# A change to a kernel

A Trainium2 kernel in Tile for eight cores. Each change is traced through the code before it is run; then its result is given, and at the end why.

## The inputs

From the reference program:

~~~python
kernel_name = 'mk_xattn_ffn_d1_seqx_r8_d7d099'
_drawn_inputs = setup_float32
def setup_float32(seed: int=0):
    np.random.seed(seed)
    _w = jnp.asarray
    def _rec_inputs():
        import jax
        import jax.numpy as jnp
        _rk = jax.random.key(0)
        x = 7.22e-05 + 1 * jax.random.normal(jax.random.fold_in(_rk, 1), (64, 64, 256), jnp.float32)
        _lenS = 64 - jax.random.randint(jax.random.fold_in(_rk, 7), (64,), 0, max(1, 64 // 4) + 1, jnp.int32)
        _lenS2 = 64 - jax.random.randint(jax.random.fold_in(_rk, 8), (64,), 0, max(1, 64 // 4) + 1, jnp.int32)
        _ctx_512P = jax.random.normal(jax.random.fold_in(_rk, 11), (64, 16, 64), jnp.float32)
        _ctx_512c = jax.random.dirichlet(jax.random.fold_in(_rk, 511), 0.3 * jnp.ones((16,), jnp.float32), (64, 64))
        _ctx_512t = jnp.einsum('bsk,bkd->bsd', _ctx_512c, _ctx_512P)
        _ctx_512t = _ctx_512t * jax.lax.rsqrt(jnp.mean(jnp.square(_ctx_512t)) + 1e-12) * 0.953939
        ctx_512 = -0.000514642 + 1.00011 * (_ctx_512t + 0.3 * jax.random.normal(jax.random.fold_in(_rk, 611), (64, 64, 64), jnp.float32))
        return (x, ctx_512)
    x, ctx_512 = _rec_inputs()
    def _L0_xattn_setup():
        import jax, jax.numpy as jnp
        import numpy as np
        B, S, E = (2, 256, 256)
        QH, KVH = (32, 8)
        D = E // QH
        G = QH // KVH
        DROPOUT = 1.0
        key = jax.random.key(0)
        k1, k2, k3 = jax.random.split(key, 3)
        q = jax.random.normal(k1, (B, S, E), dtype=jnp.float32)
        k = jax.random.normal(k2, (B, S, E // G), dtype=jnp.float32)
        v = jax.random.normal(k3, (B, S, E // G), dtype=jnp.float32)
        return {'q': q, 'k': k, 'v': v}
    _L0_xattn_all = _L0_xattn_setup()
    _L0_xattn_in = {k: v for k, v in _L0_xattn_all.items() if k in ()}
    del _L0_xattn_all
    def _L0_ffn_setup():
        import jax, jax.numpy as jnp
        import numpy as np
        HIDDEN = 256
        INTER = 96
        N_EXPERTS = 32
        TOP_K = 8
        key = jax.random.key(0)
        k = jax.random.split(key, 5)
        s = 1.0 / np.sqrt(HIDDEN)
        return {'hidden_states': jax.random.normal(k[0], (1, 128, HIDDEN), jnp.float32), 'gate_w': jax.random.normal(k[1], (HIDDEN, N_EXPERTS), jnp.float32) * s, 'w_gate': jax.random.normal(k[2], (N_EXPERTS, HIDDEN, INTER), jnp.float32) * s, 'w_up': jax.random.normal(k[3], (N_EXPERTS, HIDDEN, INTER), jnp.float32) * s, 'w_down': jax.random.normal(k[4], (N_EXPERTS, INTER, HIDDEN), jnp.float32) * (1.0 / np.sqrt(INTER))}
    _L0_ffn_all = _L0_ffn_setup()
    _L0_ffn_in = {k: v for k, v in _L0_ffn_all.items() if k in ('gate_w', 'w_gate', 'w_up', 'w_down')}
    del _L0_ffn_all
    return {'x': x, 'ctx_512': ctx_512, 'L0_ffn_gate_w': _L0_ffn_in['gate_w'], 'L0_ffn_w_gate': _L0_ffn_in['w_gate'], 'L0_ffn_w_up': _L0_ffn_in['w_up'], 'L0_ffn_w_down': _L0_ffn_in['w_down']}
def setup_float32(seed=0):
    import zlib
    import numpy as np
    out = dict(_drawn_inputs(seed))
    spreads = {}
    factors = {}
    for name, (base, spread) in spreads.items():
        noise = np.random.default_rng([zlib.crc32(name.encode()), seed]).standard_normal(out[name].shape)
        drawn = base * np.exp(spread * noise) if base else spread * noise
        out[name] = jnp.asarray(drawn.astype(out[name].dtype))
    for name, factor in factors.items():
        out[name] = (out[name] * factor).astype(out[name].dtype)
    return out
def setup_inputs():
    return {k: jnp.asarray(v).astype(jnp.bfloat16) for k, v in setup_float32(0).items()}
~~~

## The kernel

This version passes the check below.

~~~python
import numpy as np
import ml_dtypes
import concourse.bass as bass
from concourse import mybir
F32 = mybir.dt.float32
BF16 = mybir.dt.bfloat16
ALU = mybir.AluOpType
ACTF = mybir.ActivationFunctionType
AX = mybir.AxisListType
ENG = mybir.EngineType
NC = 8
NT = 4
E = 32
CAP = 2048
SCALE = 1.0 / float(np.sqrt(8.0))
def input_shard_spec():
    ax = ("core_a", "core_b", "hbm")
    return {
        "L0_ffn_w_gate": (ax, None, None),
        "L0_ffn_w_up": (ax, None, None),
        "L0_ffn_w_down": (ax, None, None),
    }
def _consts():
    ident = np.eye(128, dtype=np.float32)
    upper = np.triu(np.ones((128, 128), np.float32), 1)
    ones = np.ones((128, 128), np.float32)
    mall = np.zeros((128, 128), np.float32)
    mall[::16, :] = 1.0
    before = np.zeros((128, 8), np.float32)
    for r in range(8):
        before[16 * r, r + 1:] = 1.0
    id32 = np.tile(np.eye(32, dtype=np.float32), (4, 1))
    a = np.concatenate([ident, id32, upper, ones, mall, before], 1)
    return a.astype(ml_dtypes.bfloat16)
ORDER = """
czm_0:V czm_1:V vbm:G sel:A bn_0:V cz_1:G cz_0:V ag_0:V cz_3:V K_0:P:0 pw_0:G Ke_0:A selw:G xn_0:V
L_0:P:1 Le_0:A rl_0:G bn_1:V S_0:P:2:3:4:5 ag_1:V bn_2:V pw_1:G K_1:P:6 Sr_0_0:V ws_0:G Sr_0_3:V
Ke_1:A xn_1:G Sr_0_2:V Sr_0_1:V rl_1:G L_1:P:7 Le_1:A nr_0:V vbc:G cz_2:V mt_0:P:0 S_1:P:1:2:5:6
bn_3:V me_0:A ag_3:V T_0:P:4:3:7:0 Sr_1_1:V rl_2:G ag_2:V Sr_1_2:V ws_1:G X_0_0:A pw_2:G Sr_1_3:V
X_0_1:A V_0_0:P:2 K_2:P:5 Sr_1_0:V xn_2:G X_0_2:A V_0_1:P nr_1:V X_0_3:A V_0_2:P mt_1:P:4 ws_2:G
me_1:A pw_3:G V_0_3:P Ke_2:A L_2:P:6 rc_0:V T_1:P:3:1:7:0 at_0:V Le_2:A xo_0:V S_2:P:4:5:2:6 X_1_0:A
b2_0:V X_1_1:A a2_0:V K_3:P:3 xn_3:V p2_0:G Sr_2_3:V X_1_2:A L_3:P:1 ws_3:G x2_0:V X_1_3:A V_1_0:P:6
V_1_1:P Sr_2_0:V Le_3:A y_0:P:7 V_1_2:P V_1_3:P ye_0:A Sr_2_1:V Ke_3:A Lg_0:P:0 G_0_0:P:1 mx_0:V
nb_0:V mr_0:V G_0_1:P:4 rc_1:V th_0:A a_0_0:A ne_0:V wo_0:G G_0_2:P:7 wi_0:V U_0_0:P:5 wk_0:V
Sr_2_2:V wt_0:G U_0_1:P:3 at_1:V a_0_1:A nr_2:V wr_0:G h_0_0:V xo_1:G mt_2:P:0 wp_0:P:2 U_0_2:P:1
h_0_1:V wx_0:A a_0_2:A mpid:G wb_0:P:6:4 b2_1:V me_2:A we_0_1:A T_2:P:5:2:3:7 a2_1:V h_0_2:V p2_1:G
we_0_0:A W_0_0:V S_3:P:0:4:1:6 x2_1:G Sr_3_3:V Sr_3_0:V W_0_1:G y_1:P:6 Sr_3_2:V ye_1:A G_0_3:P:0
Sr_3_1:V Lg_1:P:6 U_0_3:P:1 a_0_3:A mx_1:V nr_3:V mr_1:V nb_1:V mt_3:P:4 h_0_3:V th_1:A me_3:A
wo_1:G ne_1:V wi_1:V T_3:P:0:4:1:6 W_0_2:V wk_1:V W_0_3:V wt_1:G X_3_0:A wr_1:G X_3_1:A D_0_0:P:0
X_3_2:A D_0_1:P V_3_0:P:4 X_3_3:A G_1_2:P:1 V_3_1:P V_3_2:P a_1_2:A V_3_3:P D_0_2:P rc_3:V G_1_1:P:6
at_3:V xo_3:V G_0_5:P:4 a_1_1:A b2_3:V G_1_0:P:1 a_0_5:A a2_3:V U_1_1:P:6 p2_3:G a_1_0:A U_0_5:P:4
X_2_0:A h_1_1:V x2_3:G U_1_2:P:1 h_0_5:V D_0_3:P h_1_2:V U_1_0:P:6 X_2_1:A c_0:P:4 y_3:P:5 h_1_0:V
G_1_3:P:1 cc_0:A X_2_2:A cs_0:G W_0_5:V V_2_0:P:2 ye_3:A V_2_1:P wp_1:P:4 X_2_3:A V_2_2:P G_0_4:P:6
wx_1:A V_2_3:P Lg_3:P:3 a_0_4:A G_3_1:P:5 rc_2:V at_2:V U_0_4:P:7 mx_3:V xo_2:V G_1_5:P:4 b2_2:V
G_1_4:P:2 a_3_1:A mr_3:V a2_2:V h_0_4:V U_1_3:P:6 a_1_3:A p2_2:G nb_3:V a_1_5:A U_3_1:P:5 W_0_4:V
x2_2:V a_1_4:A U_1_4:P:7 h_3_1:V y_2:P:1 wb_1:P:4:2 h_1_3:V ye_2:A D_0_4:P we_1_0:A h_1_4:V Lg_2:P:5
D_0_5:P th_3:A we_1_1:A mx_2:V wo_3:G ne_3:V U_1_5:P:1 W_1_2:G mr_2:V nb_2:V W_1_0:V c_2:P:6 ne_2:V
G_3_3:P:4 wi_3:V h_1_5:V U_3_3:P:7 a_3_3:A W_1_1:V c_1:P:3 D_1_0:P:2 cc_2:A wk_3:V th_2:A h_3_3:V
cc_1:A wo_2:G D_1_1:P cs_1:G W_1_3:V cs_2:G wt_3:G D_1_2:P wi_2:V W_1_4:V D_1_3:P W_1_5:V D_1_4:P
do_0:V wk_2:V D_1_5:P wt_2:G G_2_1:P:1 G_3_5:P:4 U_3_5:P:6 a_3_5:A G_3_4:P:5 a_2_1:A h_3_5:V
U_2_1:P:3 a_3_4:A U_3_4:P:7 h_2_1:V G_2_2:P:0 h_3_4:V po_3:P:4 a_2_2:A po_2:P:1 pf_3:V U_2_2:P:6
pf_2:V wr_3:G do_1:V wr_2:G G_3_2:P:5 sd_0:G h_2_2:V sd_1:G G_3_0:P:3 a_3_2:A wp_3:P:7 U_3_2:P:4
wx_3:A a_3_0:A U_3_0:P:0 h_3_2:V wp_2:P:1 wb_3:P:2:6 h_3_0:V wx_2:A G_2_3:P:5 we_3_0:A G_2_0:P:7
we_3_1:A W_3_0:V wb_2:P:3:4 a_2_0:A U_2_0:P:1 W_3_1:V W_3_3:G W_3_4:V we_2_0:A D_3_0:P:0 W_3_2:V
we_2_1:A h_2_0:V D_3_1:P a_2_3:A D_3_2:P W_2_0:V W_2_2:V U_2_3:P:2 W_3_5:G D_2_0:P:6 h_2_3:V D_3_3:P
W_2_3:V G_2_5:P:7 W_2_1:V U_2_5:P:3 a_2_5:A G_2_4:P:4 h_2_5:V D_2_1:P a_2_4:A U_2_4:P:1 W_2_5:G
D_2_2:P h_2_4:V D_3_4:P W_2_4:V D_2_3:P D_2_4:P D_2_5:P D_3_5:P do_2:V do_3:V sd_2:G sd_3:G
"""
def kernel(tc, ins, outs):
    nc = tc.nc
    x, ctx = ins["x"], ins["ctx_512"]
    gw_d, wg_d, wu_d, wd_d = (ins["L0_ffn_gate_w"], ins["L0_ffn_w_gate"],
                              ins["L0_ffn_w_up"], ins["L0_ffn_w_down"])
    out = outs[0]
    cdram = nc.inline_tensor(_consts(), name="kconsts")
    groups = [list(range(8))]
    with (
        tc.sbuf_pool(name="big", bufs=1) as big,
        tc.sbuf_pool(name="work", bufs=2) as work,
        tc.sbuf_pool(name="st", bufs=4) as st,
        tc.psum_pool(name="ps", bufs=1) as ps,
    ):
        xs = big.tile([128, NT, 256], BF16, name="xs")
        cs = big.tile([128, NT, 64], BF16, name="cs")
        csx = big.tile([128, NT, 64], BF16, name="csx")
        NCON = 128 + 32 + 384 + 8
        con = big.tile([128, NCON], BF16, name="con")
        ident = con[:, 0:128]
        id32 = con[:, 128:160]
        upper = con[:, 160:288]
        ones = con[:, 288:416]
        mall = con[:, 416:544]
        before = con[:, 544:552]
        selh = big.tile([128, 16, 128], BF16, name="selh")
        selw = big.tile([128, NC, 128], BF16, name="selw")
        gw = big.tile([128, 2, E], BF16, name="gw")
        wgr = big.tile([128, 4, 2, 96], BF16, name="wgr")
        wur = big.tile([128, 4, 2, 96], BF16, name="wur")
        wds = big.tile([128, 3, 256], BF16, name="wds")
        snd = [big.tile([128, 2, 2, 128], BF16, name=f"snd{m}") for m in range(3)]
        wgu = [big.tile([128, NC, 2, 2, 128], BF16, name=f"wgu{m}") for m in range(3)]
        wd = big.tile([128, NC, 3, 256], BF16, name="wd")
        cz = big.tile([128, 4, NT, 8, 4, 8], BF16, name="cz")
        vb = big.tile([128, 8, 8, 2, 9], BF16, name="vb")
        mhalf = big.tile([128, 1], F32, name="mhalf")
        mone = big.tile([128, 1], F32, name="mone")
        mpid = big.tile([128, 128], BF16, name="mpid")
        x1 = big.tile([128, NT, 256], F32, name="x1")
        xT = big.tile([128, 2, 512], BF16, name="xT")
        h = big.tile([128, 3, NC, 512], BF16, name="h")
        wbc = big.tile([128, NC, 512], BF16, name="wbc")
        mk = big.tile([128, NT, E], BF16, name="mk")
        wgt = big.tile([128, NT, E], F32, name="wgt")
        fin = [big.tile([128, NC, 256], BF16, name=f"fin{t}") for t in range(NT)]
        rcnt = [big.tile([128, E], BF16, name=f"rcnt{i}") for i in range(3)]
        nc.scalar.dma_start(out=con[:], in_=cdram[:, :])
        nc.scalar.preload_act_table(ACTF.Exp)
        pid_sp = nc.sync.partition_id()
        me = bass.ds(pid_sp, 1)
        xv = x[:, :, :].rearrange("(t r two) s f -> r (two s) t f", t=NT, two=2)
        cvw = ctx[:, :, :].rearrange("(t r two) s f -> r (two s) t f", t=NT, two=2)
        cvv = ctx[:, :, :].rearrange("(t r two) s f -> r two s t f", t=NT, two=2)
        nc.sync.dma_start(out=xs[:, 0:1], in_=xv[me, :, 0:1, :].rearrange("a p t f -> (a p) t f"))
        nc.sync.dma_start(out=cs[:], in_=cvw[me].rearrange("a p t f -> (a p) t f"))
        nc.sync.dma_start(out=wgr[:].rearrange("p e j i -> p e (j i)"),
                          in_=wg_d[:, :, :].rearrange("e (p j) i -> p e (j i)", j=2))
        nc.sync.dma_start(out=wur[:].rearrange("p e j i -> p e (j i)"),
                          in_=wu_d[:, :, :].rearrange("e (p j) i -> p e (j i)", j=2))
        nc.sync.dma_start(out=xs[:, 1:4], in_=xv[me, :, 1:4, :].rearrange("a p t f -> (a p) t f"))
        for b in range(2):
            nc.sync.dma_start(out=csx[64 - 64 * b:128 - 64 * b], in_=cvv[me, b].rearrange("a s t f -> (a s) t f"))
        nc.sync.dma_start(out=gw[:], in_=gw_d[:, :].rearrange("(p j) e -> p j e", j=2))
        for el in range(4):
            nc.sync.dma_start(out=wds[32 * el:32 * el + 32],
                              in_=wd_d[:, :, :].rearrange("el (m i) h -> el i m h", m=3)[el])
        with (
            tc.collective(replica_groups=groups, sems=11,
                          shared_outs=[w[:] for w in wgu] + [wd[:]] + [f[:] for f in fin] + [r[:] for r in rcnt]) as cc,
            tc.manual_schedule(engines={ENG.PE, ENG.DVE, ENG.Activation, ENG.Pool}),
        ):
            sem = list(cc.sems)
            A = [dict() for _ in range(NT)]
            on, cur = {}, [[]]
            def send(dst, src, pat):
                s = sem.pop(0)
                inc = cc.remote_dma_broadcast_einops(dst, src, remote_sem=s, repeat=pat)
                cc.wait_inc(s, inc, acquire=[dst])
            def bank(dt=F32):
                return ps.tile([128, 512 if dt == F32 else 1024], dt, name="bk", tag=f"bk{cur[0].pop(0)}")
            def engine(name):
                return nc.gpsimd if on[name] == "G" else nc.vector
            def tok(t):
                return slice(128 * t, 128 * t + 128)
            def o_czm(i):
                nc.vector.memset(cz[:, :, 0:1] if i == 0 else cz[:, :, 1:4], 0.0)
            def o_vbm():
                nc.gpsimd.memset(mhalf[:], -0.5)
                nc.gpsimd.memset(mone[:], -1.0)
                nc.gpsimd.memset(vb[:], 0.0)
                nc.gpsimd.memset(vb[0:64, :, :, 0, 8:9], 1.0)
                nc.gpsimd.memset(vb[64:128, :, :, 1, 8:9], 1.0)
            def o_sel():
                nc.scalar.copy(selh[:].rearrange("p h (a n) -> p (h a) n", a=2),
                               id32.unsqueeze(2).broadcast_to([128, 32, 64]))
            def o_selw():
                nc.gpsimd.tensor_copy(selw[:].rearrange("p q (e i) -> p (q e) i", e=4),
                                      id32.unsqueeze(2).broadcast_to([128, 32, 32]))
            def o_mpid():
                pidp = nc.gpsimd.partition_id()
                nc.gpsimd.tensor_copy(mpid[:], before[:, bass.ds(pidp, 1)].broadcast_to([128, 128]))
            def o_vbc():
                vv = vb[:].rearrange("p (t b) k g n -> p t b k g n", b=2)
                for k in range(2):
                    pp = slice(64 * k, 64 * k + 64)
                    for b in range(2):
                        src = cs if b == k else csx
                        nc.gpsimd.tensor_copy(vv[pp, :, b, :, k, 0:8], src[pp].rearrange("p t (k d) -> p t k d", k=8))
            def o_rl(m):
                for k, raw in ((0, wgr), (1, wur)):
                    nc.gpsimd.tensor_copy(snd[m][:, k].rearrange("p j (e i) -> p j e i", e=4),
                                          raw[:, :, :, 32 * m:32 * m + 32].rearrange("p e j i -> p j e i"))
            def o_ws(m):
                if m < 3:
                    send(wgu[m][:], snd[m][:], "R p k j c -> S p R k j c")
                else:
                    send(wd[:], wds[:], "R p m h -> S p R m h")
            def o_cz(t):
                for g in range(4):
                    engine(f"cz_{t}").tensor_copy(cz[:, g, t, :, g, :], cs[:, t, :].rearrange("p (k d) -> p k d", k=8))
            def o_K(t):
                kps = A[t]["k"] = bank(BF16)
                kv = kps[:].rearrange("p (c b g n) -> p c b g n", c=2, b=2, g=4)
                for c in range(2):
                    for g in range(4):
                        nc.tensor.transpose(kv[:, c, :, g, :],
                                            cz[:, g, t, 4 * c:4 * c + 4].rearrange("p k g d -> p (k g d)"), ident)
            def o_Ke(t):
                KB = A[t]["KB"] = big.tile([128, 2, 2, 4, 64], BF16, name=f"KB{t}")
                nc.scalar.copy(KB[:].rearrange("p c b g n -> p (c b g n)"), A[t]["k"][:])
            def stats(t, key, src):
                s6 = st.tile([128, 6], F32, name="s6")
                nc.vector.bn_stats(s6[:], src)
                A[t][key] = s6
            def aggr(t, key):
                mv = st.tile([128, 2], F32, name="mv")
                nc.vector.bn_aggr(mv[:], A[t][key][:])
                A[t][key] = mv
            def rstd(t, key):
                rs = st.tile([128, 1], F32, name="rs")
                nc.gpsimd.tensor_scalar(out=rs[:], in0=A[t][key][:, 1:2], scalar1=1e-5, scalar2=None, op0=ALU.add)
                nc.gpsimd.tensor_tensor(out=rs[:], in0=rs[:], in1=mhalf[:], op=ALU.pow)
                A[t][key] = (A[t][key], rs)
            def apply(eng, t, key, dst, src):
                mv, rs = A[t][key]
                eng.tensor_scalar(out=dst, in0=src, scalar1=mv[:, 0:1], scalar2=rs[:],
                                  op0=ALU.subtract, op1=ALU.mult)
            def o_bn(t):
                stats(t, "s", xs[:, t, :])
            def o_ag(t):
                aggr(t, "s")
            def o_pw(t):
                rstd(t, "s")
            def o_xn(t):
                xn = A[t]["xn"] = work.tile([128, 256], BF16, name="xn")
                apply(engine(f"xn_{t}"), t, "s", xn[:], xs[:, t, :])
            def o_L(t):
                qps = A[t]["l"] = bank(BF16)
                for c in range(2):
                    nc.tensor.transpose(qps[:, c * 128:c * 128 + 128], A[t]["xn"][:, c * 128:c * 128 + 128], ident)
            def o_Le(t):
                qT = A[t]["qT"] = big.tile([128, 2, 128], BF16, name=f"qT{t}")
                nc.scalar.copy(qT[:].rearrange("p c n -> p (c n)"), A[t]["l"][:, 0:256])
            def o_S(t):
                qT, KB = A[t]["qT"], A[t]["KB"]
                sc = A[t]["sc"] = [bank() for r in range(4)]
                for c in range(2):
                    for b in range(2):
                        for r in range(4):
                            rr = slice(32 * r, 32 * r + 32)
                            nc.tensor.matmul(sc[r][64 * b:64 * b + 64, 256 * c:256 * c + 256],
                                             lhsT=qT[rr, c, 64 * b:64 * b + 64],
                                             rhs=KB[rr, c, b].rearrange("p g n -> p (g n)"),
                                             start=True, stop=True, tile_position=(32 * r, 64 * b))
                A[t]["nm"] = work.tile([128, 2, 4, 4], BF16, name="nm")
            def o_Sr(t, r):
                nc.vector.tensor_reduce(out=A[t]["nm"][:, :, r, :],
                                        in_=A[t]["sc"][r][:].rearrange("p (c g n) -> p c g n", c=2, g=4),
                                        axis=AX.X, op=ALU.max, negate=True)
            def o_nr(t):
                nmr = A[t]["nmr"] = work.tile([128, 4, 32], BF16, name="nmr")
                nc.vector.tensor_copy(nmr[:], A[t]["nm"][:].rearrange("p c r g -> p (c r g)").unsqueeze(1).broadcast_to([128, 4, 32]))
            def o_mt(t):
                mps = A[t]["m"] = bank(BF16)
                nc.tensor.transpose(mps[:, 0:128], A[t]["nmr"][:].rearrange("p r h -> p (r h)"), ident)
            def o_me(t):
                mT = A[t]["mT"] = work.tile([128, 128], BF16, name="mT")
                nc.scalar.copy(mT[:], A[t]["m"][:, 0:128])
            def o_T(t):
                qT, KB, mT = A[t]["qT"], A[t]["KB"], A[t]["mT"]
                sb = A[t]["sb"] = [bank() for r in range(4)]
                for b in range(2):
                    for c in range(2):
                        for j in range(2):
                            o = ((b * 2 + c) * 2 + j) * 64
                            for r in range(4):
                                rr = slice(32 * r, 32 * r + 32)
                                nc.tensor.matmul(sb[r][:, o:o + 64],
                                                 lhsT=KB[rr, c, b, 2 * j:2 * j + 2, :].rearrange("p g n -> p (g n)"),
                                                 rhs=qT[rr, c, 64 * b:64 * b + 64], start=True, stop=False,
                                                 tile_position=(32 * r, 0))
                            for r in range(4):
                                rr = slice(32 * r, 32 * r + 32)
                                nc.tensor.matmul(sb[r][:, o:o + 64], lhsT=selh[rr, 8 * c + 2 * r + j, :],
                                                 rhs=mT[rr, 64 * b:64 * b + 64], start=False, stop=True,
                                                 tile_position=(32 * r, 0))
                A[t]["P"] = []
            def o_X(t, r):
                pr = work.tile([128, 2, 2, 2, 64], BF16, name=f"P{r}")
                nc.scalar.activation(pr[:].rearrange("p b c j n -> p (b c j n)"), A[t]["sb"][r][:], ACTF.Exp, scale=SCALE)
                A[t]["P"].append(pr)
            def o_V(t, r):
                if r == 0:
                    A[t]["av"] = bank()
                avv = A[t]["av"][:, 0:288].rearrange("p (h n) -> p h n", n=18)
                for c in range(2):
                    for j in range(2):
                        for b in range(2):
                            nc.tensor.matmul(avv[64 * b:64 * b + 64, 8 * c + 2 * r + j, :],
                                             lhsT=A[t]["P"][r][:, b, c, j, :],
                                             rhs=vb[:, 2 * t + b, 4 * c + r].rearrange("p g n -> p (g n)"),
                                             start=True, stop=True, tile_position=(0, 64 * b))
            def avh(t):
                return A[t]["av"][:, 0:288].rearrange("p (h n) -> p h n", n=9)
            def o_rc(t):
                rc = A[t]["rc"] = st.tile([128, 32], F32, name="rc")
                nc.vector.reciprocal(rc[:], avh(t)[:, :, 8])
            def o_at(t):
                at = A[t]["at"] = work.tile([128, 32, 8], F32, name="at")
                nc.vector.tensor_tensor(out=at[:], in0=avh(t)[:, :, 0:8],
                                        in1=A[t]["rc"][:].unsqueeze(2).broadcast_to([128, 32, 8]), op=ALU.mult)
            def o_xo(t):
                engine(f"xo_{t}").tensor_tensor(out=x1[:, t, :], in0=A[t]["at"][:].rearrange("p h d -> p (h d)"),
                                        in1=xs[:, t, :], op=ALU.add)
            def o_b2(t):
                stats(t, "s2", x1[:, t, :])
            def o_a2(t):
                aggr(t, "s2")
            def o_p2(t):
                rstd(t, "s2")
            def o_x2(t):
                xn2 = A[t]["xn2"] = work.tile([128, 256], BF16, name="xn2")
                apply(engine(f"x2_{t}"), t, "s2", xn2[:], x1[:, t, :])
            def o_y(t):
                tps = A[t]["y"] = bank(BF16)
                for j in range(2):
                    nc.tensor.transpose(tps[:, j * 128:j * 128 + 128],
                                        A[t]["xn2"][:].rearrange("p (a j) -> p j a", j=2)[:, j, :], ident)
            def o_ye(t):
                nc.scalar.copy(xT[:, :, tok(t)], A[t]["y"][:, 0:256].rearrange("p (j n) -> p j n", j=2))
            def o_Lg(t):
                lps = bank()
                for j in range(2):
                    nc.tensor.matmul(lps[:, 0:E], lhsT=xT[:, j, tok(t)], rhs=gw[:, j, :], start=(j == 0), stop=(j == 1))
                A[t]["l"] = lps[:, 0:E]
            def o_mx(t):
                t8 = A[t]["t8"] = st.tile([128, 8], F32, name="t8")
                nc.vector.max(out=t8[:], in_=A[t]["l"])
            def o_nb(t):
                nb = A[t]["nb"] = st.tile([128, 1], F32, name="nb")
                nc.vector.tensor_scalar(out=nb[:], in0=A[t]["t8"][:, 0:1], scalar1=-0.5, scalar2=None, op0=ALU.mult)
            def o_mr(t):
                z = A[t]["z"] = st.tile([128, E], F32, name="z")
                nc.vector.match_replace(out=z[:], in_to_replace=A[t]["t8"][:], in_values=A[t]["l"], imm_value=-3.0e38)
            def o_ne(t):
                nc.vector.tensor_tensor(out=mk[:, t, :], in0=A[t]["z"][:], in1=A[t]["l"], op=ALU.not_equal)
            def o_th(t):
                th = A[t]["th"] = st.tile([128, E], F32, name="th")
                nc.scalar.activation(th[:], A[t]["l"], ACTF.Tanh, scale=0.5, bias=A[t]["nb"][:])
            def o_wo(t):
                om = A[t]["om"] = st.tile([128, E], F32, name="om")
                nc.gpsimd.tensor_scalar(out=om[:], in0=A[t]["th"][:], scalar1=-0.5, scalar2=0.5, op0=ALU.mult, op1=ALU.add)
            def o_wi(t):
                nc.vector.reciprocal(A[t]["om"][:], A[t]["om"][:])
            def o_wk(t):
                pk = A[t]["pk"] = st.tile([128, E], F32, name="pk")
                den = A[t]["den"] = st.tile([128, 1], F32, name="den")
                nc.vector.scalar_tensor_tensor(out=pk[:], in0=A[t]["om"][:], scalar=-1.0, in1=mk[:, t, :],
                                               op0=ALU.add, op1=ALU.mult, accum_out=den[:])
            def o_wt(t):
                pk, den = A[t]["pk"], A[t]["den"]
                nc.gpsimd.tensor_tensor(out=den[:], in0=den[:], in1=mone[:], op=ALU.pow)
                wo = wgt[:, t, :]
                if t < 2:
                    wf = A[t]["wf"] = st.tile([128, E], BF16, name="wf")
                    wo = wf[:]
                nc.gpsimd.tensor_scalar(out=wo, in0=pk[:], scalar1=den[:], scalar2=None, op0=ALU.mult)
            def o_c(i):
                cps = A[i]["c"] = bank()
                tl = [0, 1] if i == 0 else [i + 1]
                for k, t in enumerate(tl):
                    nc.tensor.matmul(cps[:, 0:E], lhsT=ones, rhs=mk[:, t, :], start=(k == 0), stop=(k == len(tl) - 1))
            def o_cc(i):
                cn = A[i]["cn"] = st.tile([128, E], BF16, name="cn")
                nc.scalar.copy(cn[:], A[i]["c"][:, 0:E])
            def o_cs(i):
                send(rcnt[i][:], A[i]["cn"][0:16, :], "R p f -> S (R p) f")
            def o_po(t):
                pp = A[t]["p"] = bank()
                po = pp[:, 0:E]
                nc.tensor.matmul(po, lhsT=upper, rhs=mk[:, t, :], start=True, stop=False)
                nc.tensor.matmul(po, lhsT=mall, rhs=rcnt[0][:], start=False, stop=False)
                if t == 3:
                    nc.tensor.matmul(po, lhsT=mall, rhs=rcnt[1][:], start=False, stop=False)
                nc.tensor.matmul(po, lhsT=mpid[:], rhs=rcnt[t - 1][:], start=False, stop=True)
            def o_pf(t):
                wf = A[t]["wf"] = st.tile([128, E], BF16, name="wf")
                nc.vector.scalar_tensor_tensor(out=wf[:], in0=A[t]["p"][:, 0:E], scalar=float(CAP), in1=wgt[:, t, :],
                                               op0=ALU.is_lt, op1=ALU.mult)
            def o_wr(t):
                wrep = A[t]["wrep"] = work.tile([128, 4, E], BF16, name="wrep")
                nc.gpsimd.tensor_copy(wrep[:], A[t]["wf"][:].unsqueeze(1).broadcast_to([128, 4, E]))
            def o_wp(t):
                wps = A[t]["wps"] = bank(BF16)
                nc.tensor.transpose(wps[:, 0:128], A[t]["wrep"][:].rearrange("p r e -> p (r e)"), ident)
            def o_wx(t):
                wT = A[t]["wT"] = work.tile([128, 128], BF16, name="wT")
                nc.scalar.copy(wT[:], A[t]["wps"][:, 0:128])
            def o_wb(t):
                wp = A[t]["wb"] = [bank() for k in range(2)]
                for q in range(4):
                    for k in range(2):
                        rr = slice(32 * k, 32 * k + 32)
                        nc.tensor.matmul(wp[k][:, 128 * q:128 * q + 128], lhsT=selw[rr, 4 * k + q, :], rhs=A[t]["wT"][rr, :],
                                         start=True, stop=True, tile_position=(32 * k, 0))
            def o_we(t, k):
                nc.scalar.copy(wbc[:, 4 * k:4 * k + 4, tok(t)], A[t]["wb"][k][:].rearrange("p (q n) -> p q n", q=4))
            def gu(t, s, k):
                b_ = A[t][(s, k)] = bank()
                m, q0 = s // 2, 4 * (s % 2)
                for q in range(4):
                    for j in range(2):
                        nc.tensor.matmul(b_[:, 128 * q:128 * q + 128], lhsT=wgu[m][:, q0 + q, k, j, :],
                                         rhs=xT[:, j, tok(t)], start=(j == 0), stop=(j == 1))
            def o_G(t, s):
                gu(t, s, 0)
            def o_U(t, s):
                gu(t, s, 1)
            def o_a(t, s):
                sg = A[t][("a", s)] = work.tile([128, 512], BF16, name="sg", tag="sg", bufs=4)
                nc.scalar.activation(sg[:], A[t][(s, 0)][:], ACTF.Silu)
            def hs(t, s):
                return h[:, s // 2, 4 * (s % 2):4 * (s % 2) + 4, tok(t)]
            def o_h(t, s):
                nc.vector.tensor_tensor(out=hs(t, s), in0=A[t][("a", s)][:].rearrange("p (q n) -> p q n", q=4),
                                        in1=A[t][(s, 1)][:].rearrange("p (q n) -> p q n", q=4), op=ALU.mult)
            def o_W(t, s):
                eng = engine(f"W_{t}_{s}")
                q0 = 4 * (s % 2)
                eng.tensor_tensor(out=hs(t, s), in0=hs(t, s), in1=wbc[:, q0:q0 + 4, tok(t)], op=ALU.mult)
            def o_D(t, s):
                if s == 0:
                    A[t]["acc"] = bank()
                m, q0 = s // 2, 4 * (s % 2)
                for q in range(q0, q0 + 4):
                    nc.tensor.matmul(A[t]["acc"][:, 0:256], lhsT=h[:, m, q, tok(t)], rhs=wd[:, q, m, :],
                                     start=(s == 0 and q == q0), stop=(s == 5 and q == q0 + 3))
            ov = out[:, :, :].rearrange("(t r two) s f -> t (two s) r f", t=NT, two=2)
            def o_do(t):
                ot = A[t]["ot"] = big.tile([128, 256], BF16, name=f"ot{t}")
                nc.vector.tensor_tensor(out=ot[:], in0=A[t]["acc"][:, 0:256], in1=x1[:, t, :], op=ALU.add)
            def o_sd(t):
                send(fin[t][:], A[t]["ot"][:], "R p f -> S p R f")
                nc.sync.dma_start(out=ov[t], in_=fin[t][:])
            fns = {k[2:]: v for k, v in locals().items() if k.startswith("o_")}
            program = [w.split(":") for w in ORDER.split()]
            on.update({w[0]: w[1] for w in program})
            for name, _, *banks in program:
                kind, *args = name.split("_")
                cur[0] = [int(b) for b in banks]
                nc.push_named_scope(name); fns[kind](*map(int, args)); nc.pop_named_scope(name)
~~~

## The check

Each version is built for the chip and then run in the instruction-level simulator with its race detector on. The run must end, and the outputs must be finite and agree with the reference within bounds. A version can fail by a data race, a semaphore race, a deadlock, NaN or inf, wrong values, a read of memory that it has not written, or a refusal by the build. The simulator fills memory that was never written with NaN and refuses most reads of bytes that still belong to an earlier tile. Tile gives a tile its slot at its first write; tiles of one tag take their slots in the order in which the code first writes them, while other ready work may be reordered; a deadlock over slots is found when the kernel is built.

## Change 1, to the kernel above

~~~diff
--- before.py
+++ after.py
@@ -33,38 +33,40 @@
     a = np.concatenate([ident, id32, upper, ones, mall, before], 1)
     return a.astype(ml_dtypes.bfloat16)
 ORDER = """
-czm_0:V czm_1:V vbm:G sel:A bn_0:V cz_1:G cz_0:V ag_0:V cz_3:V K_0:P:0 pw_0:G Ke_0:A selw:G xn_0:V
-L_0:P:1 Le_0:A rl_0:G bn_1:V S_0:P:2:3:4:5 ag_1:V bn_2:V pw_1:G K_1:P:6 Sr_0_0:V ws_0:G Sr_0_3:V
-Ke_1:A xn_1:G Sr_0_2:V Sr_0_1:V rl_1:G L_1:P:7 Le_1:A nr_0:V vbc:G cz_2:V mt_0:P:0 S_1:P:1:2:5:6
-bn_3:V me_0:A ag_3:V T_0:P:4:3:7:0 Sr_1_1:V rl_2:G ag_2:V Sr_1_2:V ws_1:G X_0_0:A pw_2:G Sr_1_3:V
-X_0_1:A V_0_0:P:2 K_2:P:5 Sr_1_0:V xn_2:G X_0_2:A V_0_1:P nr_1:V X_0_3:A V_0_2:P mt_1:P:4 ws_2:G
-me_1:A pw_3:G V_0_3:P Ke_2:A L_2:P:6 rc_0:V T_1:P:3:1:7:0 at_0:V Le_2:A xo_0:V S_2:P:4:5:2:6 X_1_0:A
-b2_0:V X_1_1:A a2_0:V K_3:P:3 xn_3:V p2_0:G Sr_2_3:V X_1_2:A L_3:P:1 ws_3:G x2_0:V X_1_3:A V_1_0:P:6
-V_1_1:P Sr_2_0:V Le_3:A y_0:P:7 V_1_2:P V_1_3:P ye_0:A Sr_2_1:V Ke_3:A Lg_0:P:0 G_0_0:P:1 mx_0:V
-nb_0:V mr_0:V G_0_1:P:4 rc_1:V th_0:A a_0_0:A ne_0:V wo_0:G G_0_2:P:7 wi_0:V U_0_0:P:5 wk_0:V
-Sr_2_2:V wt_0:G U_0_1:P:3 at_1:V a_0_1:A nr_2:V wr_0:G h_0_0:V xo_1:G mt_2:P:0 wp_0:P:2 U_0_2:P:1
-h_0_1:V wx_0:A a_0_2:A mpid:G wb_0:P:6:4 b2_1:V me_2:A we_0_1:A T_2:P:5:2:3:7 a2_1:V h_0_2:V p2_1:G
-we_0_0:A W_0_0:V S_3:P:0:4:1:6 x2_1:G Sr_3_3:V Sr_3_0:V W_0_1:G y_1:P:6 Sr_3_2:V ye_1:A G_0_3:P:0
-Sr_3_1:V Lg_1:P:6 U_0_3:P:1 a_0_3:A mx_1:V nr_3:V mr_1:V nb_1:V mt_3:P:4 h_0_3:V th_1:A me_3:A
-wo_1:G ne_1:V wi_1:V T_3:P:0:4:1:6 W_0_2:V wk_1:V W_0_3:V wt_1:G X_3_0:A wr_1:G X_3_1:A D_0_0:P:0
-X_3_2:A D_0_1:P V_3_0:P:4 X_3_3:A G_1_2:P:1 V_3_1:P V_3_2:P a_1_2:A V_3_3:P D_0_2:P rc_3:V G_1_1:P:6
-at_3:V xo_3:V G_0_5:P:4 a_1_1:A b2_3:V G_1_0:P:1 a_0_5:A a2_3:V U_1_1:P:6 p2_3:G a_1_0:A U_0_5:P:4
-X_2_0:A h_1_1:V x2_3:G U_1_2:P:1 h_0_5:V D_0_3:P h_1_2:V U_1_0:P:6 X_2_1:A c_0:P:4 y_3:P:5 h_1_0:V
-G_1_3:P:1 cc_0:A X_2_2:A cs_0:G W_0_5:V V_2_0:P:2 ye_3:A V_2_1:P wp_1:P:4 X_2_3:A V_2_2:P G_0_4:P:6
-wx_1:A V_2_3:P Lg_3:P:3 a_0_4:A G_3_1:P:5 rc_2:V at_2:V U_0_4:P:7 mx_3:V xo_2:V G_1_5:P:4 b2_2:V
-G_1_4:P:2 a_3_1:A mr_3:V a2_2:V h_0_4:V U_1_3:P:6 a_1_3:A p2_2:G nb_3:V a_1_5:A U_3_1:P:5 W_0_4:V
-x2_2:V a_1_4:A U_1_4:P:7 h_3_1:V y_2:P:1 wb_1:P:4:2 h_1_3:V ye_2:A D_0_4:P we_1_0:A h_1_4:V Lg_2:P:5
-D_0_5:P th_3:A we_1_1:A mx_2:V wo_3:G ne_3:V U_1_5:P:1 W_1_2:G mr_2:V nb_2:V W_1_0:V c_2:P:6 ne_2:V
-G_3_3:P:4 wi_3:V h_1_5:V U_3_3:P:7 a_3_3:A W_1_1:V c_1:P:3 D_1_0:P:2 cc_2:A wk_3:V th_2:A h_3_3:V
-cc_1:A wo_2:G D_1_1:P cs_1:G W_1_3:V cs_2:G wt_3:G D_1_2:P wi_2:V W_1_4:V D_1_3:P W_1_5:V D_1_4:P
-do_0:V wk_2:V D_1_5:P wt_2:G G_2_1:P:1 G_3_5:P:4 U_3_5:P:6 a_3_5:A G_3_4:P:5 a_2_1:A h_3_5:V
-U_2_1:P:3 a_3_4:A U_3_4:P:7 h_2_1:V G_2_2:P:0 h_3_4:V po_3:P:4 a_2_2:A po_2:P:1 pf_3:V U_2_2:P:6
-pf_2:V wr_3:G do_1:V wr_2:G G_3_2:P:5 sd_0:G h_2_2:V sd_1:G G_3_0:P:3 a_3_2:A wp_3:P:7 U_3_2:P:4
-wx_3:A a_3_0:A U_3_0:P:0 h_3_2:V wp_2:P:1 wb_3:P:2:6 h_3_0:V wx_2:A G_2_3:P:5 we_3_0:A G_2_0:P:7
-we_3_1:A W_3_0:V wb_2:P:3:4 a_2_0:A U_2_0:P:1 W_3_1:V W_3_3:G W_3_4:V we_2_0:A D_3_0:P:0 W_3_2:V
-we_2_1:A h_2_0:V D_3_1:P a_2_3:A D_3_2:P W_2_0:V W_2_2:V U_2_3:P:2 W_3_5:G D_2_0:P:6 h_2_3:V D_3_3:P
-W_2_3:V G_2_5:P:7 W_2_1:V U_2_5:P:3 a_2_5:A G_2_4:P:4 h_2_5:V D_2_1:P a_2_4:A U_2_4:P:1 W_2_5:G
-D_2_2:P h_2_4:V D_3_4:P W_2_4:V D_2_3:P D_2_4:P D_2_5:P D_3_5:P do_2:V do_3:V sd_2:G sd_3:G
+wz:V czm_1:V wm_1_37:P czm_0:V sel:A bn_0:V ag_0:V cz_0:V pw_0:G cz_2:V K_0:P:0 cz_1:G xn_0:V
+wm_3_2:P Ke_0_0:V Ke_0_1:A L_0:P:1 vbm:G K_1:P:2 Le_0:A bn_1:V S_0:P:3:4:5:6 Ke_1_1:A bn_2:V
+wm_0_29:P ag_1:V Sr_0_2:V Ke_1_0:A pw_1:G Sr_0_0:V rl_1:G xn_1:V ag_2:V Sr_0_1:V L_1:P:7 pw_2:G
+wm_3_9:P Le_1:A Sr_0_3:V S_1:P:0:1:2:5 xn_2:G nr_0:V wm_4_2:P Sr_1_0:V mt_0:P:3 me_0:A Sr_1_2:V
+T_0:P:4:7:6:3 cz_3:G Sr_1_1:V rl_0:G K_2:P:0 X_0_2:A Sr_1_3:V L_2:P:2 X_0_1:A ws_0:G vbc:G nr_1:V
+X_0_3:A Ke_2_1:V mt_1:P:1 me_1:A Ke_2_0:V X_0_0:A T_1:P:6:5:7:3 rl_2:G Le_2:A bn_3:V S_2:P:1:4:0:2
+ag_3:V X_1_2:A ws_1:G pw_3:G X_1_3:A Sr_2_0:V V_0_0:P:7 V_0_1:P V_0_2:P X_1_0:A V_0_3:P ws_2:G
+Sr_2_3:V K_3:P:3 xn_3:G X_1_1:A rc_0:V V_1_0:P:1 Sr_2_2:V ws_3:G at_0:V L_3:P:6 V_1_1:P V_1_2:P
+Sr_2_1:V Le_3:A wm_0_13:P xo_0:G nr_2:V mt_2:P:2 b2_0:V V_1_3:P wm_4_5:P me_2:A Ke_3_0:A a2_0:V
+rc_1:V T_2:P:5:0:7:6 p2_0:G Ke_3_1:A at_1:V X_2_0:A xo_1:G S_3:P:4:2:1:3 x2_0:V X_2_1:A y_0:P:5
+Sr_3_0:V selw:G ye_0:A V_2_0:P:0 X_2_2:A V_2_1:P b2_1:V G_0_2:P:5 X_2_3:A a2_1:V Sr_3_3:V V_2_2:P
+p2_1:G G_0_1:P:4 a_0_2:A Sr_3_1:V Lg_0:P:7 G_0_0:P:6 x2_1:G Sr_3_2:V V_2_3:P G_0_5:P:3 mx_0:V nb_0:V
+U_0_2:P:2 a_0_0:A nr_3:V mr_0:V rc_2:V a_0_1:A mt_3:P:1 y_1:P:5 at_2:V G_0_4:P:6 ye_1:A xo_2:V
+th_0:A U_0_4:P:4 me_3:A ne_0:V a_0_4:A wo_0:G T_3:P:0:5:1:7 a_0_5:A h_0_4:V U_0_0:P:6 X_3_0:A b2_2:V
+G_1_5:P:3 h_0_2:V G_1_1:P:4 a2_2:V h_0_0:V p2_2:G U_0_1:P:2 X_3_2:A Lg_1:P:6 G_1_3:P:0 x2_2:V
+X_3_1:A h_0_1:V U_0_5:P:1 X_3_3:A G_0_3:P:5 wi_0:V a_1_1:A wk_0:V V_3_0:P:2 h_0_5:V V_3_1:P wt_0:G
+V_3_2:P V_3_3:P G_1_0:P:7 mx_1:V rc_3:V U_1_1:P:1 at_3:V wr_0:G a_0_3:A mr_1:V G_1_4:P:4 xo_3:V
+a_1_3:A h_1_1:V y_2:P:2 U_0_3:P:5 a_1_0:A b2_3:V U_1_0:P:0 ye_2:A ne_1:V nb_1:V a_1_5:A a2_3:V
+h_0_3:V wp_0:P:1 p2_3:G U_1_5:P:7 th_1:A a_1_4:A G_1_2:P:2 wx_0:A h_1_5:V wo_1:G x2_3:G Lg_2:P:3
+c_0:P:6 wb_0:P:5:4 mx_2:V G_2_4:P:1 mr_2:V h_1_0:V we_0_1:A U_1_4:P:7 cc_0:A nb_2:V we_0_0:A ne_2:V
+wi_1:V G_2_3:P:4 th_2:A wk_1:V a_1_2:A W_0_1:V y_3:P:0 wt_1:G U_1_2:P:6 W_0_0:V ye_3:A W_0_5:V
+a_2_4:A G_2_5:P:5 W_0_2:V wo_2:G wr_1:G a_2_3:A Lg_3:P:3 cs_0:G c_1:P:2 U_1_3:P:0 mx_3:V cc_1:A
+mr_3:V h_1_4:V cs_1:G D_0_0:P:1 W_0_4:G nb_3:V D_0_1:P wi_2:V th_3:A ne_3:V h_1_2:V wp_1:P:4
+U_2_3:P:2 wx_1:A a_2_5:A h_1_3:V c_2:P:7 U_2_4:P:3 cc_2:A U_2_5:P:4 wo_3:G W_0_3:G h_2_4:V D_0_2:P
+wk_2:V wi_3:V G_3_4:P:6 h_2_3:V wb_1:P:5:7 h_2_5:V G_2_2:P:0 we_1_0:A wk_3:V cs_2:G G_3_1:P:3 wt_2:G
+a_3_4:A W_1_0:V G_3_2:P:2 we_1_1:A W_1_2:G D_0_3:P a_2_2:A W_1_5:V G_2_0:P:4 a_3_2:A D_0_4:P a_2_0:A
+G_3_0:P:5 a_3_1:A U_3_1:P:6 mpid:G wt_3:G D_0_5:P U_2_2:P:7 do_0:V po_2:P:0 D_1_0:P:2 pf_2:V W_1_1:V
+wr_2:G G_2_1:P:1 h_2_2:V W_1_4:G U_2_1:P:4 h_3_1:V a_2_1:A wp_2:P:3 po_3:P:0 W_1_3:V wx_2:A D_1_1:P
+h_2_1:V wb_2:P:7:1 U_3_2:P:6 pf_3:V we_2_0:A wr_3:G sd_0:G D_1_2:P a_3_0:A h_3_2:V W_2_2:G U_3_0:P:3
+we_2_1:A U_3_4:P:4 h_3_0:V U_2_0:P:0 wp_3:P:7 D_1_3:P h_2_0:V wx_3:A W_2_1:G D_1_4:P W_2_0:V D_1_5:P
+W_2_4:V W_2_3:V wb_3:P:5:6 h_3_4:V G_3_5:P:1 we_3_0:A G_3_3:P:3 do_1:V a_3_5:A W_3_0:V U_3_3:P:7
+sd_1:G we_3_1:A W_3_2:G D_2_0:P:0 a_3_3:A W_3_1:V D_2_1:P W_2_5:V U_3_5:P:4 D_2_2:P h_3_5:V D_2_3:P
+W_3_4:V D_3_0:P:5 h_3_3:V D_2_4:P W_3_5:V W_3_3:V D_2_5:P D_3_1:P do_2:V D_3_2:P sd_2:G D_3_3:P
+D_3_4:P D_3_5:P do_3:V sd_3:G
 """
 def kernel(tc, ins, outs):
     nc = tc.nc
@@ -76,8 +78,8 @@
     groups = [list(range(8))]
     with (
         tc.sbuf_pool(name="big", bufs=1) as big,
-        tc.sbuf_pool(name="work", bufs=2) as work,
-        tc.sbuf_pool(name="st", bufs=4) as st,
+        tc.sbuf_pool(name="work", bufs=4) as work,
+        tc.sbuf_pool(name="st", bufs=8) as st,
         tc.psum_pool(name="ps", bufs=1) as ps,
     ):
         xs = big.tile([128, NT, 256], BF16, name="xs")
@@ -93,6 +95,7 @@
         before = con[:, 544:552]
         selh = big.tile([128, 16, 128], BF16, name="selh")
         selw = big.tile([128, NC, 128], BF16, name="selw")
+        wz = big.tile([128, 128], BF16, name="wz")
         gw = big.tile([128, 2, E], BF16, name="gw")
         wgr = big.tile([128, 4, 2, 96], BF16, name="wgr")
         wur = big.tile([128, 4, 2, 96], BF16, name="wur")
@@ -151,6 +154,12 @@
                 return nc.gpsimd if on[name] == "G" else nc.vector
             def tok(t):
                 return slice(128 * t, 128 * t + 128)
+            def o_wz():
+                nc.vector.memset(wz[:], 0.25)
+            def o_wm(i, n):
+                wps = ps.tile([128, 512], F32, name="bk", tag=f"bk{i}")
+                for k in range(n):
+                    nc.tensor.matmul(wps[:, 0:128], lhsT=wz[:], rhs=wz[:], start=True, stop=True)
             def o_czm(i):
                 nc.vector.memset(cz[:, :, 0:1] if i == 0 else cz[:, :, 1:4], 0.0)
             def o_vbm():
@@ -194,9 +203,15 @@
                     for g in range(4):
                         nc.tensor.transpose(kv[:, c, :, g, :],
                                             cz[:, g, t, 4 * c:4 * c + 4].rearrange("p k g d -> p (k g d)"), ident)
-            def o_Ke(t):
-                KB = A[t]["KB"] = big.tile([128, 2, 2, 4, 64], BF16, name=f"KB{t}")
-                nc.scalar.copy(KB[:].rearrange("p c b g n -> p (c b g n)"), A[t]["k"][:])
+            def o_Ke(t, c):
+                if "KB" not in A[t]:
+                    A[t]["KB"] = big.tile([128, 2, 2, 4, 64], BF16, name=f"KB{t}")
+                dst = A[t]["KB"][:, c].rearrange("p b g n -> p (b g n)")
+                src = A[t]["k"][:, 512 * c:512 * c + 512]
+                if on[f"Ke_{t}_{c}"] == "A":
+                    nc.scalar.copy(dst, src)
+                else:
+                    nc.vector.tensor_copy(dst, src)
             def stats(t, key, src):
                 s6 = st.tile([128, 6], F32, name="s6")
                 nc.vector.bn_stats(s6[:], src)
@@ -273,11 +288,11 @@
                                 nc.tensor.matmul(sb[r][:, o:o + 64], lhsT=selh[rr, 8 * c + 2 * r + j, :],
                                                  rhs=mT[rr, 64 * b:64 * b + 64], start=False, stop=True,
                                                  tile_position=(32 * r, 0))
-                A[t]["P"] = []
+                A[t]["P"] = {}
             def o_X(t, r):
                 pr = work.tile([128, 2, 2, 2, 64], BF16, name=f"P{r}")
                 nc.scalar.activation(pr[:].rearrange("p b c j n -> p (b c j n)"), A[t]["sb"][r][:], ACTF.Exp, scale=SCALE)
-                A[t]["P"].append(pr)
+                A[t]["P"][r] = pr
             def o_V(t, r):
                 if r == 0:
                     A[t]["av"] = bank()
@@ -406,7 +421,7 @@
             def o_U(t, s):
                 gu(t, s, 1)
             def o_a(t, s):
-                sg = A[t][("a", s)] = work.tile([128, 512], BF16, name="sg", tag="sg", bufs=4)
+                sg = A[t][("a", s)] = big.tile([128, 512], BF16, name=f"sg{t}{s}")
                 nc.scalar.activation(sg[:], A[t][(s, 0)][:], ACTF.Silu)
             def hs(t, s):
                 return h[:, s // 2, 4 * (s % 2):4 * (s % 2) + 4, tok(t)]
~~~

### Trace

1. The hunks in order.
   - `ORDER` is rewritten. New words are `wz`, `wm_i_n` and `Ke_t_c`, most banks change, and several engine letters change (`xo_0:G`, `xn_2:G` and others).
   - Pools: `work` goes from 2 to 4 bufs, `st` from 4 to 8.
   - A new tile `wz`, [128,128] BF16, 256 bytes per partition.
   - New `o_wz` (VectorE memset of `wz`) and `o_wm(i, n)` (n matmuls into columns 0:128 of a fresh tile of tag `bk{i}`).
   - `o_Ke` is split by c, each half copied by ScalarE or VectorE.
   - `A[t]["P"]` becomes a dict keyed by r.
   - `sg` becomes 24 `big` tiles `sg{t}{s}` of 1024 bytes.

2. Does the space still fit?
   - In `big`: xs 2048, cs and csx 1024, con 1104, selh 4096, selw 2048, wz 256, gw 128, wgr and wur 3072, wds 1536, snd 3072, wgu 24576, wd 12288, cz 8192, vb 2304, mhalf and mone about 64, mpid 256, x1 4096, xT 2048, h 24576, wbc 8192, mk and wgt 768, fin 16384, rcnt 192, KB 8192, qT 2048, ot 2048, sg 24576. That is 159184 bytes.
   - `work` is 7232 × 4 = 28928, with P0 to P3 supplying 4096 of each set. `st` is about 960 × 8 = 7680.
   - The total is 195792. The Trainium skill, in its SBUF page, gives about 208 KiB usable, or 212992 bytes, so about 17 KB remain and the space question closes.

3. Are the `wm` matmuls legal and supplied? `nc.vector.memset(wz[:], 0.25)` is the first word, so `wz` has a writer before `wm_1_37`. Both operands are BF16 in SBUF and the output is 128 fp32 columns inside one bank. `fns` finds `wz` and `wm` through `o_wz` and `o_wm`, and the name splits into (1, 37). Nothing reads the result, so the tile can be released once its matmuls are done.

4. Do the bank tags cross a late reader at the start?
   - `wm_1_37` takes bank 1, K_0 takes 0, `wm_3_2` takes 3. `Ke_0_0` and `Ke_0_1` read bank 0. L_0 takes 1 after the warm-up and K_1 takes 2.
   - S_0 takes 3, 4, 5, 6. `wm_0_29` takes 0 after both Ke_0 halves. `wm_3_9` takes 3 after `Sr_0_0`. S_1 takes 0, 1, 2, 5 after the warm-up on 0, Le_0, both Ke_1 halves and `Sr_0_2`. mt_0 takes 3.
   - T_0 takes 4, 7, 6, 3 after Sr_0_1, Le_1, Sr_0_3 and me_0. K_2 takes 0 after `Sr_1_0`; L_2 takes 2 after `Sr_1_2`. mt_1 takes 1 after `Sr_1_1`.
   - T_1 takes 6, 5, 7, 3 after X_0_2, Sr_1_3, X_0_1 and X_0_3. S_2 takes 1, 4, 0, 2 after me_1, X_0_0, both Ke_2 halves and Le_2.
   - Every reader on this stretch is written before the next owner, so no slot cycle appears here.

5. Is the split `Ke` whole? For c = 0 the source is columns 0:512 and for c = 1 columns 512:1024 of the BF16 bank, matching `"p (c b g n)"` with 2·4·64 = 512. Both halves of each t stand before S_t: `Ke_0_0`, `Ke_0_1` precede S_0, and `Ke_1_1`, `Ke_1_0` precede S_1. The two engines read one PSUM bank, which the skill's PSUM page calls a collision when simultaneous, reads included. The language layer's bank tracking serializes a same-bank pair of two engines within a tensor, so that suspicion falls away.

6. `X` and `V` by key. T_0's readers run in the order X_0_2, X_0_1, X_0_3, X_0_0, all before V_0_0. `A[t]["P"][r] = pr` puts each under its own r, where the old append would have permuted them. For t = 2 the words run X_2_0, X_2_1, V_2_0, X_2_2, V_2_1, X_2_3, V_2_2, V_2_3, so each V_2_r follows its X_2_r. The dict is what makes the new order right.

7. Which moved words now stand ahead of the writers they need?
   - `cz_0`, `cz_2` and `cz_1` follow `czm_1` and `czm_0`. `selw` now stands late, but `wb_0` is later still. `mpid` stands before `po_2`. `vbc` follows `vbm` and precedes V_0_0.
   - `vbm:G` has moved. Before, it was the third word; now the line reads `... cz_0:V pw_0:G cz_2:V K_0:P:0 cz_1:G xn_0:V wm_3_2:P Ke_0_0:V Ke_0_1:A L_0:P:1 vbm:G`. Besides filling `vb`, `o_vbm` does `nc.gpsimd.memset(mhalf[:], -0.5)` and the same for `mone`.

8. Who reads `mhalf` before that? `pw_0` calls `rstd(0, "s")`, whose third line is `nc.gpsimd.tensor_tensor(out=rs[:], in0=rs[:], in1=mhalf[:], op=ALU.pow)`. So the word `pw_0` emits a full [128,1] read of `mhalf` several words before `vbm` emits its only write. Could another line write it? `mhalf` is named in its `big.tile` line, in `o_vbm` and in `rstd`, and nowhere else. The diff's line offsets from the `o_vbm` hunk to the next one (+9 on both sides) leave the body of `o_vbm` unchanged.

9. Could scheduling rescue it? The emission order fixes the dependency. The read comes first, so the later memset is a write after a read and must wait for `pw_0`. Both words are also on GpSimd in this order. A reorder cannot place the memset first without breaking that edge. `mhalf` gets its slot only at a first write, so at this read it holds nothing any instruction has written.

10. The consequence along the data path: `rs` for t = 0 feeds `xn_0`, L_0 and S_0. If the read were allowed, the NaN fill would go through `pow` into tile 0's queries. The first event is the read itself, before any NaN is produced. `mone` is safe, since `wt_0` comes much later, and `pw_1` follows `vbm`.

11. Weighing. The certain fault, on every schedule, is `pw_0` reading `mhalf` before `vbm` has written it. Space, the `Ke` split, the dict and the banks walked give no earlier fault; the later banks were not walked to the end. The forecast is a refusal for a read of never-written memory, with NaN as the less likely name for the same fault.

Verdict before the run: it reads memory that it has not written, or goes out of bounds (chance of passing: 3 in 100).

### Result

The version read memory that it had not written, or went out of bounds.

~~~text
concourse.bass_interp.WorkerFailure: Worker process crashed during simulation: 1 (exit code 1), 2 (exit code 1), 3 (exit code 1), 4 (exit code 1), 5 (exit code 1), 6 (exit code 1), 7 (exit code 1), 8 (exit code 1)
Worker 1 raised RuntimeError: Attempt to read data for sbuf tensor mhalf_126 (id: 26) accessed memory that's uninitialized
(The other workers' errors are in this exception's `raised`, and on stderr.)
~~~

## Trying a fix

Steps 7 to 9 found it: `sbuf tensor mhalf_126` is the tile `mhalf`, which `pw_0:G` reads before `vbm:G` writes it. All eight workers exit. The moved word is the fault; a repair can put `vbm:G` ahead of `pw_0:G`.

~~~diff
--- before.py
+++ after.py
@@ -34,6 +34,6 @@
     return a.astype(ml_dtypes.bfloat16)
 ORDER = """
-wz:V czm_1:V wm_1_37:P czm_0:V sel:A bn_0:V ag_0:V cz_0:V pw_0:G cz_2:V K_0:P:0 cz_1:G xn_0:V
-wm_3_2:P Ke_0_0:V Ke_0_1:A L_0:P:1 vbm:G K_1:P:2 Le_0:A bn_1:V S_0:P:3:4:5:6 Ke_1_1:A bn_2:V
+wz:V czm_1:V wm_1_37:P czm_0:V sel:A bn_0:V ag_0:V cz_0:V vbm:G pw_0:G cz_2:V K_0:P:0 cz_1:G xn_0:V
+wm_3_2:P Ke_0_0:V Ke_0_1:A L_0:P:1 K_1:P:2 Le_0:A bn_1:V S_0:P:3:4:5:6 Ke_1_1:A bn_2:V
 wm_0_29:P ag_1:V Sr_0_2:V Ke_1_0:A pw_1:G Sr_0_0:V rl_1:G xn_1:V ag_2:V Sr_0_1:V L_1:P:7 pw_2:G
 wm_3_9:P Le_1:A Sr_0_3:V S_1:P:0:1:2:5 xn_2:G nr_0:V wm_4_2:P Sr_1_0:V mt_0:P:3 me_0:A Sr_1_2:V
~~~

`mhalf`, `mone` and `vb` are now written by the first GpSimd word, ahead of every reader, and no bank or tile is added. The remaining risk is a fault that the read hid. Walked to the last word, each bank's readers stand before its next owner, every helper word follows its producers, eleven sends meet eleven semaphores, and the larger pools leave about 17 KB. That makes a pass likely. Chance of passing: 93 in 100.

The patched version passed the check.

The run confirms the read and the rest of the order in the simulator; the patched version was not run on a chip. The patch cures the fault and keeps the change. It gives up the late place of the three `vb` memsets, which now stand ahead of `pw_0` and `cz_1` on GpSimd. Only the small memset of `mhalf` had to move: `o_sel`, whose word also precedes `pw_0`, could hold it.

## Why change 1 failed

Dependencies follow emission order, so a read emitted before the sole write of its bytes cannot see it; the code and the message bear this out. In the passing kernel `vbm:G` was the third word, and that position alone protected the read.

A chip could be harmed too (not run): `pow` would take whatever bytes lay in SBUF as its exponent, so tile 0's queries would be wrong unless those bytes happened to hold -0.5.

The trace in hindsight. The forecast was right, and by the true cause; steps 7 to 9 decided it. Step 1 is false in its list of engine letters that change, "(`xo_0:G`, `xn_2:G` and others)": `xn_2:G` stands in both orders; `xn_3`, from V to G, is a true example. In step 2 the sums 159184 and 28928 recount. The conclusion on space stands. The walk of step 4 leaves out `wm_4_2`, which takes bank 4 between `Sr_0_1` and `T_0`; its conclusion stands, since nothing reads that tile. Step 10 expected the read to be met before any NaN, and the message confirms it. Step 11 left the later banks unwalked; the patched version moves only `vbm:G`, which takes no bank, and passed, which settles that doubt in the simulator and nothing about the chip.

To carry over. When a change reorders a program list whose words each emit several instructions, check every side write in a moved word, such as a constant's memset, against the first word that reads it.
